# A change to a kernel

A Trainium2 kernel in raw Bass. Each change is traced through the code before it is run; then its result is given, and at the end why.

## The inputs

From the reference program:

~~~python
kernel_name = 'mk_gnn_preln_d2_gnn_r8_27dfb2'
~~~

The reference program's inputs, by name, type and shape:

~~~text
x: float32 [6250, 512]
src: int32 [100000]
dst: int32 [100000]
L0_gnn_W_src: float32 [512, 512]
L0_gnn_b_src: float32 [512]
L0_gnn_W_dst: float32 [512, 512]
L0_gnn_b_dst: float32 [512]
L0_gnn_W_val: float32 [512, 512]
L0_gnn_b_val: float32 [512]
L0_gnn_attn_l: float32 [8, 64]
L0_gnn_attn_r: float32 [8, 64]
L1_gnn_W1: float32 [512, 512]
L1_gnn_b1: float32 [512]
L1_gnn_W2: float32 [512, 512]
L1_gnn_b2: float32 [512]
~~~

## The kernel

This version passes the check below. Parts that the changes do not touch are left out, as marked.

~~~python
import numpy as np
import concourse.bass as bass
from concourse import mybir
from contextlib import ExitStack
F32 = mybir.dt.float32
BF16 = mybir.dt.bfloat16
F16 = mybir.dt.float16
I32 = mybir.dt.int32
ALU = mybir.AluOpType
ACT = mybir.ActivationFunctionType
AX = mybir.AxisListType
ds = bass.ds
P = 128
N, E, D, H = 6250, 100000, 512, 8
F = D // H
KC = D // P
TILES = -(-N // P)
NP = TILES * P
LAST = N - (TILES - 1) * P
J = -(-E // P)
EP = J * P
SLOTS = 8
BANKS = 4
AW = D + H
class Cut:
    def __init__(self, chunks):
        self.chunks = chunks
        self.edges = chunks * P
        self.groups = EP // self.edges
        self.slots = SLOTS // chunks
        unroll = 2 * self.slots
        self.steps = -(-(self.groups + TILES - 1) // unroll) * unroll
        self.blocks = -(-self.steps // P)
GAT, GCN = Cut(2), Cut(1)
UNITS = J // 2
RING = {2: 4, 1: 8}
GE = GAT.edges
GROUPS = GAT.groups
SP = GAT.steps
XL = 8
OS = 8
EARLY_X1 = 20
IDX = 24
PER_IDX = IDX // 2
GPAD = -(-J // IDX) * IDX
LAG = 2
OFFS = 8
MSGS = 3
PAIRS = 3
WB = 12
JB = 17
HB = J // JB
EB = 13
EL_BATCHES = 22
PCOLS = J - EL_BATCHES * EB
PB = -(-PCOLS // P)
Q = 4
ZW = 184
KT = 4
NA = -(-TILES // KT)
EARLY = 6
V1 = 28
HB1 = TILES // 2
HT = 4
ER_LOAD = 104
SB = 7
BIG = 1e38
EPS = 1e-5
SLOPE = 0.2
class Step:
    def __init__(self, k, j, count, inner, turn=None):
        self.k, self.j, self.count, self.inner, self.turn = k, j, count, inner, turn
    def live(self, lag=0):
        return self.inner or 0 <= self.k - lag < self.count
    def past(self, n, lag=0):
        return self.inner or self.k - lag >= n
def pipelined(eng, count, unroll, lag, body, tail=0):
    lo = -(-(lag + unroll) // unroll) * unroll
    hi = lo + (count - tail - lo) // unroll * unroll
    for k in range(lo):
        body(Step(k, k % unroll, count, False, k // unroll))
    if hi > lo:
        with eng.Fori(0, (hi - lo) // unroll) as i:
            for j in range(unroll):
                body(Step(i * unroll + (lo + j), j, count, True, i + lo // unroll))
    for k in range(max(lo, hi), count + lag):
        body(Step(k, k % unroll, count, False, k // unroll))
def build(nc, x, src, dst, W_src, b_src, W_dst, b_dst, W_val, b_val, attn_l, attn_r, W1, b1, W2, b2, out):
    ctx = ExitStack()
    with ctx:
        def sb(name, shape, dt=F32):
            return ctx.enter_context(nc.sbuf_tensor(name, shape, dt))
        def ps(name, shape):
            return ctx.enter_context(nc.psum_tensor(name, shape, F32))
        def sem(name):
            return ctx.enter_context(nc.semaphore(name))
        def dram(name, shape, dt=F32):
            return nc.dram_tensor(name, shape, dt, kind="Internal").ap()
        src_rows = dram("src_rows", [GROUPS, GE], I32)
        dst_rows = dram("dst_rows", [GROUPS, GE], I32)
        el_tab = dram("el_tab", [NP, H])
        er_tab = dram("er_tab", [EP + NP, H])
# ... lines 103 to 106 left out
        low_tab = dram("low_tab", [PB * P, P], F16)
# ... lines 108 to 113 left out
        edge = sb("edge", [P, 2 * J * H])
# ... lines 115 to 117 left out
        ident = sb("ident", [P, P])
# ... lines 119 to 139 left out
        src_flat = sb("src_flat", [P, GCN.steps], I32)
        need_i = [sb(f"need_i{c.chunks}", [P, c.blocks], I32) for c in (GAT, GCN)]
        slotcol_i = [sb(f"slotcol_i{c.chunks}", [P, c.blocks], I32) for c in (GAT, GCN)]
        ends_row = sb("ends_row", [1, UNITS + 1], I32)
        src_group = sb("src_group", [P, GPAD], I32)
        ndrel = [sb(f"ndrel{c.chunks}", [P, c.steps * c.chunks]) for c in (GAT, GCN)]
        slot_i = [sb(f"slot_i{c.chunks}", [1, 8 + c.blocks * P], I32) for c in (GAT, GCN)]
        hist = sb("hist", [P, TILES])
        dinv = sb("dinv", [P, TILES])
        ind = sb("ind", [P, TILES])
        small = sb("small", [P, 8, TILES])
        er_idx = sb("er_idx", [P, TILES], I32)
        el_idx = sb("el_idx", [P, 2, EB], I32)
        el_rows = sb("el_rows", [P, 2, EB * H])
        zeros = el_rows[:, :, :].rearrange("p b n -> p (b n)")[:, 0:ZW]
        sc_rows = sb("sc_rows", [P, SB, H])
        sc_idx = sb("sc_idx", [P, SB], I32)
        row_idx = sb("row_idx", [P, 2, IDX], I32)
        slot_row = [src_flat[0:1, 0:GAT.steps], src_flat[0:1, 0:GCN.steps]]
        need_row = [src_flat[0:1, GAT.steps:GAT.steps + GAT.steps // 2],
                    ndrel[0][0:1, 0:GCN.steps // 2].bitcast(I32)]
        edgecols_i = sb("edgecols_i", [P, 2], I32)
        edgecols = sb("edgecols", [P, 2])
        stepcols = [sb(f"stepcols{c.chunks}", [P, 6, c.blocks]) for c in (GAT, GCN)]
        tail_st = sb("tail_st", [P, 2, H])
        carry = sb("carry", [P, H])
        el = edge[:, 0:J * H].rearrange("p (j h) -> p j h", h=H)
# ... lines 167 to 173 left out
        eler = eler_hots[:, :].rearrange("p (t q) -> p t q", q=2 * H)
# ... lines 175 to 184 left out
        def x1_early(t):
            return early_x1[:, t, :] if t < 8 else rows[:, t - 8, :] if t < 16 else wmat[:, t - 16, 0:D]
        class Region:
            def __init__(self, ap):
                self.ap, self.at = ap, 0
            def __call__(self, n):
                self.at += n
                assert self.at <= self.ap.shape[1]
                return self.ap[:, self.at - n:self.at]
# ... lines 194 to 212 left out
        low_f = part(J)
# ... lines 214 to 231 left out
        ringed = part.at
        halves = [slice(half * (J // 2), (half + 1) * (J // 2)) for half in range(2)]
        b_i = [part(c.blocks * 2 * c.edges).bitcast(I32).rearrange("p (b s e) -> p b s e", b=c.blocks, s=2)
               for c in (GAT, GCN)]
        b_f = part(2 * 2 * GE).rearrange("p (b s e) -> p b s e", b=2, s=2)
        src_far = part(Q * P).bitcast(F16).rearrange("p (b n) -> p b n", b=2)
        el_parts = part(3 * NA * KT * H // 2).bitcast(BF16).rearrange("p (s k h a) -> p s k h a", s=3, k=KT, h=H)
        el_rest = part(TILES * H).rearrange("p (t h) -> p t h", h=H)
        low_T = part(PB * P // 2).bitcast(F16).rearrange("p (b n) -> p b n", n=P)
        def ht_out(slot):
            return rows[:, (4, 5, 0, 1)[slot], :]
        def acc(t):
            return big[:, ds(t * AW, D)]
        def first(t):
            return big[:, ds(t * D, D)]
        mm = [ps("mm0", [P, D]), ps("mm1", [P, D])]
        tr = [ps("tr0", [P, D]), ps("tr1", [P, D])]
        sm = [ps("sm0", [P, D]), ps("sm1", [P, D])]
        hist_ps = ps("hist_ps", [P, D])
        misc = ps("misc", [P, D])
        sum_ps, half_ps = mm + tr, sm + [hist_ps, misc]
# ... lines 253 to 258 left out
        dve_setup, folded = sem("dve_setup"), sem("folded")
        x_in = [sem(f"x_in{c}") for c in range(TILES // XL + 1)]
        stat_set, ln_set, std_set, h_set, h_turned, hT_set, eler_set, eler_sum = map(sem, (
            "stat_set", "ln_set", "std_set", "h_set", "h_turned", "hT_set", "eler_set", "eler_sum"))
        ht_in = x_in[0:HT]
        far_dist, far_set = sem("far_dist"), sem("far_set")
        el_kept, er_zeroed, wval_in, v_sum, v_set, step_of_set = map(sem, (
            "el_kept", "er_zeroed", "wval_in", "v_sum", "v_set", "step_of_set"))
        v_kept = [sem("v_kept0"), sem("v_kept1")]
        el_in = [sem("el_in0"), sem("el_in1")]
        srcdst_in = [sem("srcdst_in0"), sem("srcdst_in1")]
        er_scattered, er_in, w_kept, el_idx_set, sc_idx_set = map(sem, (
            "er_scattered", "er_in", "w_kept", "el_idx_set", "sc_idx_set"))
        el_placed = sem("el_placed")
        w_in = [sem(f"w_in{k}") for k in range(GAT.blocks)]
        dve_prep, pe_prep, hot_set, hot_used, std_deg, er_idx_set, w_exp = map(sem, (
            "dve_prep", "pe_prep", "hot_set", "hot_used", "std_deg", "er_idx_set", "w_exp"))
        w_turned, w_placed, big_zeroed = map(sem, ("w_turned", "w_placed", "big_zeroed"))
        low_kept, src_hot_set, el_summed, a_hot_set, el_masked, el_picked = map(sem, (
            "low_kept", "src_hot_set", "el_summed", "a_hot_set", "el_masked", "el_picked"))
        low_in = [sem(f"low_in{b}") for b in range(4)]
        ht_kept, low_before = low_in, [16 * len(range(n, TILES, HT)) for n in range(HT)]
        gcn_rows_in = [sem(f"gcn_rows_in{u}") for u in range(RING[1])]
# ... lines 282 to 304 left out
                hT_set=sem(f"{n}_hT_set"), summed=sem(f"{n}_summed"), tab_set=sem(f"{n}_tab_set"),
                seeded=sem(f"{n}_seeded"), kept=[sem(f"{n}_kept0"), sem(f"{n}_kept1")]))
        b_in = [sem("b1_in"), sem("b2_in")]
        y_set, out_set = sem("y_set"), sem("out_set")
        x1_in = x_in + [sem(f"x1_in{n}") for n in range(len(x_in), OS)]
        x1_before = [16 + low_before[n] if n < HT else 16 if n < len(x_in) else 0 for n in range(OS)]
        x1_early_in, out_kept = sem("x1_early_in"), sem("out_kept")
        def slot_total(t, par, per=16):
            return (t - par) * (per // 2) + per
        def all_kept(eng, pair, per=16):
            eng.wait_ge(pair[0], per * ((TILES + 1) // 2))
            eng.wait_ge(pair[1], per * (TILES // 2))
        waits_passed = {eng: sem(f"waits_passed_{eng}") for eng in ("pool", "dve")}
        def wait_alone(name, eng, which, value):
            eng.wait_ge(which, value)
            eng.sem_inc(waits_passed[name], 1)
        def on_all(vec):
            return vec.rearrange("(a n) -> a n", a=1).broadcast_to([P, D])
        block = ctx.enter_context(nc.Block())
# ... lines 324 to 326 left out
        def _(dve):
            def did(ins):
                prep[0] += 1
                ins.then_inc(dve_prep, 1)
                dve.wait_ge(dve_prep, prep[0])
            def issue(ins):
                prep[0] += 1
                ins.then_inc(dve_prep, 1)
            def settle():
                dve.wait_ge(dve_prep, prep[0])
            def turned():
                pe_steps[0] += 1
                dve.wait_ge(pe_prep, pe_steps[0])
# ... lines 340 to 344 left out
            for n, c in enumerate((GAT, GCN)):
                dve.wait_ge(firsts_in[n], 32)
                G = c.groups
# ... lines 348 to 437 left out
            def histogram(b, par, begun):
                if begun:
                    dve.wait_ge(hot_used, b - 1)
                dve.tensor_tensor(hot_low[:, par, :, :],
                                  low_f[:, ds(b * JB, JB)].unsqueeze(2).to_broadcast([P, JB, P]),
                                  iota[:, :].unsqueeze(1).to_broadcast([P, JB, P]), ALU.is_equal).then_inc(hot_set, 1)
                dve.tensor_tensor(hot_blk[:, par, :, :],
                                  blk_f[:, ds(b * JB, JB)].unsqueeze(2).to_broadcast([P, JB, TILES]),
                                  iota[:, 0:TILES].unsqueeze(1).to_broadcast([P, JB, TILES]),
                                  ALU.is_equal).then_inc(hot_set, 1)
            def first_layer(s):
                if s.live() and s.j % 2 == 1:
                    histogram(s.turn * 2 + s.j // 2, s.j // 2 % 2, s.inner or s.k >= 4)
                if s.live(2):
                    t, par = s.k - 2, s.j % 2
                    dve.wait_ge(eler_sum, t + 1)
                    dve.tensor_tensor(eler[:, t, :], mm[par][:, 0:2 * H], blr[:, :], ALU.add).then_inc(eler_set, 1)
            pipelined(dve, TILES, 4, 2, first_layer)
            pipelined(dve, HB - HB1, 2, 0, lambda s: histogram(s.k + HB1, s.j, True))
# ... lines 457 to 466 left out
            did(dve.scalar_tensor_tensor(small[:, 5, :], hist[:, :], 0.0, small[:, 3, :], ALU.is_gt, ALU.mult))
            dve.tensor_tensor(er_idx[:, :], small[:, 5, :], small[:, 0, :], ALU.add).then_inc(er_idx_set, 1)
            did(dve.tensor_scalar(ind[:, :], hist[:, :], 0.0, None, ALU.is_gt))
            dve.wait_ge(h_set, TILES)
# ... lines 471 to 477 left out
            whole = TILES // KT
            def split(at, to):
                as_is = lambda ap: ap[:, 0:whole * KT, :].rearrange("p (a k) h -> p a k h", k=KT)
                parts = el_parts[:, at, :, :, :]
                return ((parts[:, :, :, 0:whole].rearrange("p k h a -> p a k h"), as_is(to)),
                        (parts[:, 0, :, whole], to[:, whole * KT, :]))
            did(dve.memset(el_parts[:, :, 1:, :, whole:], 0.0))
            for part, left in enumerate((eler[:, :, 0:H], el_rest, el_rest)):
                for to, value in split(part, left):
                    issue(dve.tensor_copy(to, value))
                settle()
                if part < 2:
                    for (to, value), (_, rest) in zip(split(part, left), split(part, el_rest)):
                        issue(dve.tensor_tensor(rest, value, to, ALU.subtract))
                    settle()
            marks["parts"] = prep[0]
            turned()
            did(dve.tensor_copy(low_T[:, 0:PB, :], misc[:, 0:PB * P].rearrange("p (b n) -> p b n", n=P)))
            marks["low_T"] = prep[0]
            blocks = [(n, c, b) for n, c in enumerate((GAT, GCN)) for b in range(c.blocks)]
            def to_turn(i):
                n, c, b = blocks[i]
                if b == 0:
                    if n == 1:
                        dve.wait_ge(chunks_in, 32)
                    dve.wait_ge(srcdst_in[n], 16 * c.blocks)
                half = b_f[:, i % 2, :, 0:c.edges]
                if n == 1:
                    issue(dve.tensor_copy(half[:, 0, :], b_i[n][:, b, 0, :]))
                issue(dve.tensor_scalar(half[:, 1, :], b_i[n][:, b, 1, :], tile0[n][:, b:b + 1], -1.0,
                                        ALU.subtract, ALU.mult))
                marks[f"block{i}"] = prep[0]
# ... lines 510 to 551 left out
            pipelined(dve, PCOLS // Q, 4, 3, pick)
            dve.wait_ge(el_picked, PCOLS // Q)
            dve.wait_ge(borders_in, 32)
            did(dve.tensor_copy(edgecols[:, :], edgecols_i[:, :]))
# ... lines 556 to 563 left out
            def carries(local, is_max, back):
# ... lines 565 to 585 left out
                did(dve.tensor_copy(carry[:, :], misc[:, 2 * P:2 * P + H]))
            dve.wait_ge(er_in, 16)
            def er_local(h):
                issue(dve.tensor_tensor_scan(top[:, :, h], cont[:, 0:J], er[:, :, h], 0.0, ALU.mult, ALU.add))
# ... lines 590 to 593 left out
            marks["er"] = prep[0]
            def scores(at):
                did(dve.tensor_tensor(el[:, at, :], el[:, at, :], er[:, at, :], ALU.add))
                did(dve.scalar_tensor_tensor(el[:, at, :], el[:, at, :], SLOPE, el[:, at, :], ALU.mult, ALU.max))
            early, late = slice(0, PCOLS), slice(PCOLS, J)
            scores(early)
            for h in range(H):
                issue(dve.tensor_tensor_scan(top[:, early, h], pen[:, early], el[:, early, h], -BIG, ALU.add, ALU.max))
            settle()
            dve.wait_ge(el_placed, EL_BATCHES)
            scores(late)
            def top_local(h):
                issue(dve.tensor_tensor_scan(top[:, late, h], pen[:, late], el[:, late, h], top[:, PCOLS - 1, h:h + 1],
                                             ALU.add, ALU.max))
            carries(top_local, True, False)
            for h in range(H):
                issue(dve.scalar_tensor_tensor(top[:, :, h], pen_head, carry[:, h:h + 1], top[:, :, h], ALU.add, ALU.max))
            settle()
            marks["top"] = prep[0]
            def back_local(h):
                issue(dve.tensor_tensor_scan(top[:, ::-1, h], pen[:, 1:J + 1][:, ::-1], top[:, ::-1, h], -BIG,
                                             ALU.add, ALU.max))
# ... lines 616 to 626 left out
            did(dve.memset(big[:, scanned:ringed], 0.0))
            dve.wait_ge(w_kept, 32)
            for b in range(GAT.blocks):
                n_w = min(P, SP - b * P)
# ... lines 631 to 636 left out
            def load_offs(a, k):
                return nc.values_load_multi_w_load_instructions(
                    a["slot"][0:1, ds(k, OFFS)], engines=(mybir.EngineType.DVE,), min_val=0,
                    max_val=(TILES - 1) * AW, skip_runtime_bounds_check_because="clamped when the table is made")[1]
# ... lines 641 to 674 left out
                def step(s):
                    if s.j % OFFS == 0:
                        offs[0] = load_offs(a, s.k)
                    if s.live(LAG):
                        w, bank = s.k - LAG, (s.j - LAG) % BANKS
                        dve.wait_ge(a["step_sum"], w + 1)
                        if s.past(1, LAG):
                            dve.wait_ge(a["acc_added"], w)
                        o = offs[0][s.j % OFFS]
                        dve.tensor_tensor(big[:, ds(o, D)], big[:, ds(o, D)], sum_ps[bank][:, :], ALU.add).then_inc(a["acc_added"], 1)
# ... lines 685 to 688 left out
            def bank_out(m, s, lag):
                if s.live(lag):
                    t, par = s.k - lag, (s.j - lag) % 2
                    dve.wait_ge(m["turned"], t + 1)
                    if s.past(2, lag):
                        dve.wait_ge(m["summed"], t - 1)
                    dve.tensor_copy(rows[:, 4 + par, :], tr[par][:, :]).then_inc(m["hT_set"], 1)
# ... lines 696 to 736 left out
            def between(s):
                if s.live():
                    t = s.k
                    dve.scalar_tensor_tensor(acc(t), acc(t), dinv[:, ds(t, 1)], bias[:, :],
                                             ALU.mult, ALU.add).then_inc(mids[1]["y_set"], 1)
                bank_out(mids[1], s, 2)
# ... lines 743 to 747 left out
            def finish(s, base, x1):
                if s.live():
                    t = s.k + base
                    dve.scalar_tensor_tensor(acc(t), acc(t), dinv[:, ds(t, 1)], bias[:, :],
                                             ALU.mult, ALU.add).then_inc(y_set, 1)
                if s.live(1):
                    t = s.k - 1 + base
                    dve.wait_ge(y_set, t + 1)
                    dve.scalar_tensor_tensor(acc(t), acc(t), 0.0, x1(s.k - 1, (s.j - 1) % OS),
                                             ALU.max, ALU.add).then_inc(out_set, 1)
            dve.wait_ge(x1_early_in, 16 * EARLY_X1)
            pipelined(dve, EARLY_X1, OS, 1, lambda s: finish(s, 0, lambda k, slot: x1_early(k)))
            def loaded(k, slot):
                dve.wait_ge(x1_in[slot], (k - slot) * (16 // OS) + (16 + x1_before[slot]))
                return gcn_ring[:, slot, :]
            pipelined(dve, TILES - EARLY_X1, OS, 1, lambda s: finish(s, EARLY_X1, loaded))
        @block.sync
        def _(sp):
# ... lines 766 to 776 left out
            def load_firsts(n, c):
                by_group = dst_line.rearrange("(g e) -> g e", e=c.edges)
                with nc.allow_non_contiguous_dma(reason="first and last dst of every group"):
                    for s in range(2):
                        sp.dma_start(g_i[n][s], by_group[:, s * (c.edges - 1):s * (c.edges - 1) + 1].rearrange(
                            "g e -> e g")).then_inc(firsts_in[n], 16)
# ... lines 783 to 797 left out
            sp.dma_start(first(TILES - 1)[0:LAST, :], x[(TILES - 1) * P:N, :]).then_inc(x_in[TILES // XL], 16)
            sp.dma_start(src_flat[:, 0:J], src_rows.rearrange("g e -> (g e)").rearrange("(p j) -> p j", j=J)).then_inc(edges_in, 16)
            sp.wait_ge(folded, 10)
            sp.dma_start(wmat[:, :, 0:D], W_val.rearrange("(k p) n -> p k n", p=P)).then_inc(wval_in, 16)
# ... lines 802 to 812 left out
            sp.dma_start(er_tab[0:EP, :].rearrange("(p j) h -> p (j h)", j=J).rearrange("p (r n) -> p r n", n=ZW),
                         zeros.unsqueeze(1).to_broadcast([P, J * H // ZW, ZW])).then_inc(er_zeroed, 16)
            def keep_ht(s):
                t = s.k
                sp.wait_ge(hT_set, t + 1)
                sp.dma_start(ht_tab[ds(t, 1), :, :].rearrange("a p n -> p (a n)"), ht_out(s.j)).then_inc(ht_kept[s.j], 16)
# ... lines 819 to 821 left out
            whole = GCN.groups // P
            sp.dma_start(b_i[1][:, 0:whole, 0, :], src_chunks[0:whole * P, :].rearrange(
                "(b p) e -> p b e", p=P)).then_inc(chunks_in, 16)
            sp.dma_start(b_i[1][0:GCN.groups - whole * P, whole, 0, :], src_chunks[whole * P:, :]).then_inc(chunks_in, 16)
            sp.wait_ge(eler_set, TILES)
            sp.dma_start(el_tab.rearrange("(t p) h -> p t h", p=P), eler[:, :, 0:H]).then_inc(el_kept, 16)
            for n in range(HT):
                sp.wait_ge(ht_kept[n], 16 * len(range(n, TILES, HT)))
            sp.wait_ge(dve_prep, marks["low_T"])
            sp.dma_start(low_tab.rearrange("(b r) n -> r b n", r=P), low_T[:, :, :]).then_inc(low_kept, 16)
            sp.wait_ge(low_kept, 16)
            def load_tabs(n):
                steps = (GAT, GCN)[n].steps
                sp.wait_ge(ends_kept, 32)
                sp.wait_ge(tabs_kept, 64)
                sp.dma_start(ends_row[:, 0:UNITS], ends_tab[n]).then_inc(tabs_in, 16)
                sp.dma_start(slot_row[n], slot_tab[n].rearrange("b p -> (b p)")[0:steps].rearrange(
                    "(a n) -> a n", a=1)).then_inc(tabs_in, 16)
                with nc.allow_non_contiguous_dma(reason="the count of every second step"):
                    sp.dma_start(need_row[n], need_tab[n].rearrange("b p -> (b p)")[0:steps].rearrange(
                        "(a n two) -> a n two", a=1, two=2)[:, :, 1]).then_inc(tabs_in, 16)
            def load_idx(at, b):
                sp.dma_start(row_idx[:, b, :], src_group[:, ds(at, IDX)]).then_inc(idx_in[b], 16)
            def relay(a, done):
                units, freed, free = a["units"], a["freed"], [None]
                def step(s):
                    g, u = s.k, s.j % units
                    sp.wait_ge(a["rows_in"][u], (g - u) * (32 // units) + (32 + a["rows_before"][u]))
                    sp.sem_inc(a["rows_ready"], 1)
                    if s.j % PER_IDX == 0 and (s.inner or g + PER_IDX < UNITS):
# ... lines 852 to 859 left out
                    if s.past(freed):
                        sp.wait_ge(done, free[0][s.j % 4])
                        sp.sem_inc(a["slot_free"], 1)
                pipelined(sp, UNITS, 2 * PER_IDX, 0, step)
            def load_low(s):
                if s.past(4):
                    sp.wait_ge(src_hot_set, (s.k - 3) * (KT - 1))
                    sp.wait_ge(far_dist, s.k - 3)
                if not s.inner and s.k == ER_LOAD:
                    sp.wait_ge(er_scattered, 16 * TILES)
                    sp.dma_start(er.rearrange("p j h -> p (j h)"),
                                 er_tab[0:EP, :].rearrange("(p j) h -> p (j h)", j=J)).then_inc(er_in, 16)
                sp.dma_start(low_all[:, s.j, :], low_tab[ds(s.k * Q, Q), :].rearrange("q n -> (q n)").rearrange(
                    "(a n) -> a n", a=1).broadcast_to([P, Q * P])).then_inc(low_in[s.j], 16)
            pipelined(sp, PCOLS // Q, 4, 0, load_low, tail=PCOLS // Q - ER_LOAD)
            sp.wait_ge(dve_prep, marks["tables"])
            load_idx(0, 0)
            sp.wait_ge(el_placed, EL_BATCHES)
            load_tabs(0)
            by_part = w_tab.rearrange("g n -> (g n)").rearrange("(p n) -> p n", p=P)
            for half, at in enumerate(halves):
                at = slice(at.start * H, at.stop * H)
                sp.wait_ge(w_exp, half + 1)
                sp.dma_start(by_part[:, at], edge[:, at]).then_inc(w_kept, 16)
            sp.wait_ge(v_sum, TILES)
            sp.dma_start(wmat[:, :, 0:D], W1.rearrange("(k p) n -> p k n", p=P)).then_inc(mids[0]["w_in"], 16)
            relay(agg[0], agg[0]["msg_set"])
            sp.wait_ge(rden_set, 2)
            load_tabs(1)
            def keep_table(m, tab, s, lag):
                if s.live(lag):
                    t, par = s.k - lag, (s.j - lag) % 2
                    sp.wait_ge(m["tab_set"], t + 1)
                    sp.dma_start(tab[ds(t * P, P), :], rows[:, 6 + par, :]).then_inc(m["kept"][par], 16)
# ... lines 894 to 918 left out
            def between(s):
                keep_table(mids[1], h3_tab, s, 0)
# ... lines 921 to 930 left out
            def load_x1(k, slot):
                sp.dma_start(gcn_ring[:, slot, :], x1_tab[ds((k + EARLY_X1) * P, P), :]).then_inc(x1_in[slot], 16)
            for slot in range(OS):
                load_x1(slot, slot)
            def keep_early(s):
                t = s.k
                sp.wait_ge(out_set, t + 1)
                sp.dma_start(out[ds(t * P, P), :], acc(t)).then_inc(out_kept, 16)
            pipelined(sp, EARLY_X1, OS, 0, keep_early)
            def keep_late(s):
                t = s.k + EARLY_X1
                sp.wait_ge(out_set, t + 1)
                if s.inner or t < TILES - 1:
                    sp.dma_start(out[ds(t * P, P), :], acc(t)).then_inc(out_kept, 16)
                else:
                    sp.dma_start(out[t * P:N, :], acc(t)[0:LAST, :]).then_inc(out_kept, 16)
                if s.inner or t + OS < TILES:
                    load_x1(s.k + OS, s.j)
# ... lines 949 to 951 left out
        def _(pool):
# ... lines 953 to 955 left out
            pool.memset(edgecols_i[:, :], -1).then_inc(pad_set, 1)
            pool.memset(zeros, 0.0).then_inc(pad_set, 1)
            pool.memset(ident[:, :], 0.0).then_inc(const_set, 1)
            pool.memset(ones[:, :], 1.0).then_inc(const_set, 1)
            pool.memset(tri[:, :], 1.0).then_inc(const_set, 1)
# ... lines 961 to 974 left out
            for n, c in enumerate((GAT, GCN)):
                pool.wait_ge(dve_prep, marks[f"gidx{n}"])
                for b in range(c.blocks):
                    for s, tab in enumerate((src_rows, dst_rows)):
                        if s == 0:
                            continue
                        by_group = tab if c.chunks == 2 else tab.rearrange("g (c e) -> (g c) e", e=c.edges)
                        pool.indirect_dma_start(b_i[n][:, b, s, :], None, by_group,
                                                bass.IndirectOffsetOnAxis(ap=gidx[n][:, b:b + 1], axis=0)).then_inc(srcdst_in[n], 16)
            pool.wait_ge(el_kept, 16)
            pool.wait_ge(edges_in, 16)
            def batch(s):
                g, b = s.k, s.j
                if s.live():
                    pool.tensor_copy(el_idx[:, b, :], src_flat[:, ds(g * EB + PCOLS, EB)]).then_inc(el_idx_set, 1)
                    wait_alone("pool", pool, el_idx_set, g + 1)
                    for n in range(EB):
                        pool.indirect_dma_start(
                            el_rows[:, b, n * H:(n + 1) * H], None, el_tab,
                            bass.IndirectOffsetOnAxis(ap=el_idx[:, b, n:n + 1], axis=0)).then_inc(el_in[b], 16)
                if s.live(1):
                    g, b = s.k - 1, (s.j - 1) % 2
                    wait_alone("pool", pool, el_in[b], (g - b) * (8 * EB) + 16 * EB)
                    pool.tensor_copy(edge[:, ds(g * (EB * H) + PCOLS * H, EB * H)], el_rows[:, b, :]).then_inc(el_placed, 1)
                    wait_alone("pool", pool, el_placed, g + 1)
            for k in range(EARLY):
                batch(Step(k, k % 2, EL_BATCHES, False))
            pool.wait_ge(er_idx_set, 1)
            pool.wait_ge(er_zeroed, 16)
            for i in range(TILES // SB):
                if i > 0:
                    wait_alone("pool", pool, er_scattered, i * (16 * SB))
                pool.tensor_copy(sc_idx[:, :], er_idx[:, i * SB:(i + 1) * SB]).then_inc(sc_idx_set, 1)
                pool.tensor_copy(sc_rows[:, :, :], eler[:, i * SB:(i + 1) * SB, H:2 * H]).then_inc(sc_idx_set, 1)
                wait_alone("pool", pool, sc_idx_set, i * 2 + 2)
                for n in range(SB):
                    pool.indirect_dma_start(er_tab, bass.IndirectOffsetOnAxis(ap=sc_idx[:, n:n + 1], axis=0),
                                            sc_rows[:, n, :], None).then_inc(er_scattered, 16)
                batch(Step(EARLY + i, (EARLY + i) % 2, EL_BATCHES, False))
            for k in range(EARLY + TILES // SB, EL_BATCHES + 1):
                batch(Step(k, k % 2, EL_BATCHES, False))
            pool.wait_ge(dve_prep, marks["er"])
            pool.memset(big[:, ringed:], 0.0).then_inc(big_zeroed, 1)
            pool.wait_ge(w_kept, 32)
            for b in range(GAT.blocks):
                if b >= 2:
                    pool.wait_ge(w_turned, 4 * (b - 1))
                pool.indirect_dma_start(w_rows[:, b % 2, :], None, w_tab,
                                        bass.IndirectOffsetOnAxis(ap=gidx[0][:, b:b + 1], axis=0)).then_inc(w_in[b], 16)
            def gather(tab, a, ring):
                def step(s):
                    g, u, b = s.k, s.j % a["units"], s.j // PER_IDX
                    if s.past(a["units"]):
                        wait_alone("pool", pool, a["slot_free"], g - a["units"] + 1)
                    if s.j % PER_IDX == 0:
                        wait_alone("pool", pool, idx_in[b], s.turn * 16 + (16 + a["idx_before"][b]))
                    for i in range(2):
                        n = s.j % PER_IDX * 2 + i
                        pool.indirect_dma_start(
                            ring[:, 2 * u + i, :], None, tab,
                            bass.IndirectOffsetOnAxis(ap=row_idx[:, b, n:n + 1], axis=0)).then_inc(a["rows_in"][u], 16)
                pipelined(pool, UNITS, 2 * PER_IDX, 0, step)
            pool.wait_ge(dve_prep, marks["tables"])
            all_kept(pool, v_kept)
            gather(v_tab, agg[0], rows)
            def seed(m, s, lag):
                if s.live(lag):
                    t, par = s.k - lag, (s.j - lag) % 2
                    wait_alone("pool", pool, m["tab_set"], t + 1)
                    pool.tensor_tensor(acc(t), rows[:, 6 + par, :], rows[:, 6 + par, :], ALU.add).then_inc(m["seeded"], 1)
            def residual(s):
                if s.live():
                    t, par = s.k, s.j
                    wait_alone("pool", pool, xr_scaled, t + 1)
                    wait_alone("pool", pool, xb_set, t + 1)
                    pool.tensor_tensor(acc(t), acc(t), rows[:, par, :], ALU.add).then_inc(x1_set, 1)
                if s.live(5):
                    t, par = s.k - 5, (s.j - 5) % 2
                    wait_alone("pool", pool, x1_kept[par], slot_total(t, par))
                seed(mids[0], s, 5)
# ... lines 1055 to 1059 left out
            def between(s):
                seed(mids[1], s, 3)
# ... lines 1062 to 1068 left out
            def load_ht(t, slot):
                act.dma_start(ht_ring[:, slot, :], ht_tab[ds(t, 1), :, :].rearrange("a p n -> p (a n)")).then_inc(ht_in[slot], 16)
# ... lines 1071 to 1093 left out
            def value(s):
                t, par = s.k, s.j % 2
                act.wait_ge(v_sum, t + 1)
                if s.past(2):
                    act.wait_ge(v_kept[par], slot_total(t - 2, par))
                act.activation(rows[:, par, :], sm[par][:, :], ACT.Copy).then_inc(v_set, 1)
                if s.inner or t + HT < TILES:
                    load_ht(t + HT, s.j)
                act.wait_ge(v_set, t + 1)
                act.dma_start(v_tab[ds(t * P, P), :], rows[:, par, :]).then_inc(v_kept[par], 16)
# ... lines 1104 to 1106 left out
            def far(s):
                g, par = s.k, s.j % 2
                act.wait_ge(low_in[s.j], (g - s.j) * 4 + (16 + low_before[s.j]))
                act.activation(src_far[:, par, :], low_all[:, s.j, :], ACT.Abs, bias=far_id[:, 0:1]).then_inc(far_dist, 1)
                act.wait_ge(far_dist, g + 1)
                if s.past(2):
                    act.wait_ge(el_summed, g - 1)
                act.activation(src_hot[:, par, KT - 1, :], src_far[:, par, :], ACT.Relu,
                               bias=ones[:, 0:1], scale=-1.0).then_inc(far_set, 1)
# ... lines 1116 to 1121 left out
            def weights_out(n, b):
                at = ds(n * WB, WB) if isinstance(n, int) and n * WB + WB <= SP or not isinstance(n, int) else slice(n * WB, SP)
                n_w = WB if not isinstance(n, int) else min(WB, SP - n * WB)
                act.activation(w_ps[b][:, 0:n_w, :], w_step[:, at, :], ACT.Copy).then_inc(w_ps_set, 1)
# ... lines 1126 to 1155 left out
            def table_out(m, s, lag):
                if s.live(lag):
                    t, par = s.k - lag, (s.j - lag) % 2
                    act.wait_ge(m["summed"], t + 1)
                    if s.past(2, lag):
                        act.wait_ge(m["seeded"], t - 1)
                        act.wait_ge(m["kept"][par], slot_total(t - 2, par))
                    act.activation(rows[:, 6 + par, :], mm[par][:, :], ACT.Copy).then_inc(m["tab_set"], 1)
# ... lines 1164 to 1178 left out
            def between(s):
                if s.live(1):
                    t, par = s.k - 1, (s.j - 1) % 2
                    act.wait_ge(mids[1]["y_set"], t + 1)
                    if s.past(2, 1):
                        act.wait_ge(mids[1]["turned"], t - 1)
                    act.activation(rows[:, 2 + par, :], acc(t), ACT.Relu,
                                   scale=dinv[:, ds(t, 1)]).then_inc(mids[1]["h_set"], 1)
                table_out(mids[1], s, 3)
# ... lines 1188 to 1190 left out
        def _(pe):
# ... lines 1192 to 1212 left out
            def turn(bank, slot, done):
                for k in range(KC):
                    last = nc.tensor.transpose(bank[:, k * P:(k + 1) * P], rows[:, slot, k * P:(k + 1) * P], ident[:, :])
                last.then_inc(done, 1)
            def product(bank, slot, rhs, done):
                for k in range(KC):
                    last = nc.tensor.matmul(bank, rows[:, slot, k * P:(k + 1) * P], rhs(k), start=(k == 0), stop=(k == KC - 1))
                last.then_inc(done, 1)
            def histogram(b, par):
                pe.wait_ge(hot_set, 2 * b + 2)
                for j in range(JB):
                    first_one = isinstance(b, int) and b == 0 and j == 0
                    last_one = isinstance(b, int) and b == HB - 1 and j == JB - 1
                    last = pe.matmul(hist_ps[:, 0:TILES], hot_low[:, par, j, :], hot_blk[:, par, j, :],
                                     start=first_one, stop=last_one)
                last.then_inc(hot_used, 1)
            def first_layer(s):
                if s.live():
# ... lines 1231 to 1235 left out
                if s.live(1):
# ... lines 1237 to 1240 left out
                    for k in range(KC):
                        last = pe.matmul(mm[slot % 2][:, 0:2 * H], ht_out(slot)[:, k * P:(k + 1) * P], wmat[:, k, D:D + 2 * H],
                                         start=(k == 0), stop=(k == KC - 1))
                    last.then_inc(eler_sum, 1)
                if s.live() and s.j % 2 == 1:
                    histogram(s.turn * 2 + s.j // 2, s.j // 2 % 2)
            pipelined(pe, TILES, HT, 1, first_layer)
            def value(s):
                t, par = s.k, s.j % 2
                pe.wait_ge(ht_in[s.j], (t - s.j) * 4 + 32)
                if s.past(2):
                    pe.wait_ge(v_set, t - 1)
                for k in range(KC):
                    last = pe.matmul(sm[par][:, :], ht_ring[:, s.j, k * P:(k + 1) * P], wmat[:, k, 0:D],
                                     start=(k == 0), stop=(k == KC - 1))
                last.then_inc(v_sum, 1)
            values_done = [HB - HB1]
            def values(n):
                for t in range(values_done[0], values_done[0] + n):
                    value(Step(t, t % HT, TILES, False))
                values_done[0] += n
            def value_and_histogram(s):
                value(s)
                histogram(s.k + HB1, s.j % 2)
            pe.wait_ge(wval_in, 16)
            pipelined(pe, HB - HB1, HT, 0, value_and_histogram, tail=1)
            values(1)
            pe.wait_ge(dve_prep, marks["hist"])
            pe.matmul(misc[:, 0:TILES], ones[:, :], hist[:, :], start=True, stop=True)
            pe.matmul(misc[:, P:P + TILES], tri[:, :], hist[:, :], start=True, stop=True).then_inc(pe_prep, 1)
            values(1)
            pe.wait_ge(dve_prep, marks["low"])
            for b in range(PB):
                last = pe.transpose(misc[:, b * P:(b + 1) * P], low_f[:, b * P:(b + 1) * P], ident[:, :])
            last.then_inc(pe_prep, 1)
            values(2)
            i = 0
            for c in (GAT, GCN):
                for b in range(c.blocks):
                    pe.wait_ge(dve_prep, marks[f"block{i}"])
                    for s in range(1 if c.chunks == 2 else 0, 2):
                        for h in range(c.chunks):
                            last = pe.transpose(tr[i % 2][:, (c.chunks * s + h) * P:(c.chunks * s + h + 1) * P],
                                                b_f[:, i % 2, s, h * P:(h + 1) * P], ident[:, :])
                    last.then_inc(pe_prep, 1)
                    i += 1
                    if i in (4, 8):
                        values(1)
            assert values_done[0] == V1
            def pick(s):
# ... lines 1291 to 1295 left out
                for q in range(Q):
                    for kt in range(KT):
                        for part in range(3):
                            last = pe.matmul(sum_ps[bank][:, q * NA * H:(q + 1) * NA * H],
                                             src_hot[:, par, kt, q * P:(q + 1) * P], el_parts[:, part, kt, :, :],
                                             start=(kt == 0 and part == 0), stop=(kt == KT - 1 and part == 2))
                last.then_inc(el_summed, 1)
            pipelined(pe, PCOLS // Q, 4, 0, pick)
            for n, before in enumerate((3, 9, 5)):
                values(before)
                pe.wait_ge(dve_prep, marks["ends"][n])
                for i in range(2):
                    last = pe.transpose(misc[0:H, i * P:(i + 1) * P], tail_st[:, i, :], ident[:, :])
                last.then_inc(pe_prep, 1)
                pe.wait_ge(dve_prep, marks["carried"][n])
                lo = 1 if n == 2 else 0
                pe.transpose(misc[:, 2 * P:2 * P + H], carry_row[:, 2, lo:lo + P], ident[0:H, 0:H]).then_inc(pe_prep, 1)
            values(TILES - values_done[0])
            for b in range(GAT.blocks):
# ... lines 1315 to 1325 left out
                def step(s):
                    w, bank = s.k, s.j % PAIRS
                    pe.wait_ge(a["onehot_set"], w + 1)
                    pe.wait_ge(w_col_set, w + 1)
                    pe.wait_ge(a["msg_set"], w + 1)
                    if s.past(PAIRS):
                        pe.wait_ge(a["acc_added"], 2 * (w - PAIRS + 1))
                    for n in range(2):
                        for bank_ps, lo, hi in ((sum_ps[bank], 0, AW // 2), (half_ps[bank], AW // 2, AW)):
                            last = pe.matmul(bank_ps[:, 0:hi - lo], onehot[:, s.j % 2, n, :], msgs[:, s.j % MSGS, n, lo:hi],
                                             start=(n == 0), stop=(n == 1))
                    last.then_inc(a["step_sum"], 1)
# ... lines 1338 to 1381 left out
_INS = ["x", "src", "dst", "L0_gnn_W_src", "L0_gnn_b_src", "L0_gnn_W_dst", "L0_gnn_b_dst", "L0_gnn_W_val", "L0_gnn_b_val",
        "L0_gnn_attn_l", "L0_gnn_attn_r", "L1_gnn_W1", "L1_gnn_b1", "L1_gnn_W2", "L1_gnn_b2"]
def kernel(**inputs):
    import concourse.bacc as bacc
    from concourse.bass_utils import run_bass_kernel_spmd as run
    nc = bacc.Bacc("TRN2", target_bir_lowering=False, num_devices=1)
    arrays, args = {}, []
    for name in _INS:
        a = np.ascontiguousarray(inputs[name])
        arrays[name] = a
        args.append(nc.dram_tensor(name, a.shape, mybir.dt.from_np(a.dtype), kind="ExternalInput").ap())
    out = nc.dram_tensor("out", [N, D], F32, kind="ExternalOutput").ap()
    build(nc, *args, out)
    return run(nc, [arrays], core_ids=[0]).results[0]["out"]
~~~

## The check

Each version is built for the chip and then run in the instruction-level simulator with its race detector on. The run must end, and the outputs must be finite and agree with the reference within bounds. A version can fail by a data race, a semaphore race, a deadlock, NaN or inf, wrong values, a read of memory that it has not written, or a refusal by the build. The simulator fills memory that was never written with NaN and refuses most reads of bytes that still belong to an earlier tile. The race detector takes semaphore waits and drains, with what follows from them, as order. Queue order serves between TensorE's matmuls and transposes, except in the row-tile case below; on another engine it does not order a compute instruction's write after an earlier compute instruction's read, whatever the distance. It also counts as data races, when nothing orders them, two engines on one PSUM bank and 32-partition quadrant, reads included; two matmuls from different row tiles of one tiling mode into one bank and quadrant; and two Pool instructions in which different Q7 cores both read or both write the same 16 partitions, the cores being counted from each operand's start partition. A wait on an engine's compute instruction covers its earlier compute instructions. Most reads of SBUF or PSUM bytes last written under another tensor's name are refused, padding included.

## Change 1, to the kernel above

~~~diff
--- before.py
+++ after.py
@@ -50,20 +50,19 @@
 WB = 12
 JB = 17
 HB = J // JB
-EB = 13
-EL_BATCHES = 22
-PCOLS = J - EL_BATCHES * EB
+AHEAD = 8
+GCOLS = 2
+PCOLS = J - GCOLS
 PB = -(-PCOLS // P)
 Q = 4
 ZW = 184
 KT = 4
 NA = -(-TILES // KT)
-EARLY = 6
+EARLY = min(80, GCOLS)
 V1 = 28
 HB1 = TILES // 2
 HT = 4
 ER_LOAD = 104
-SB = 7
 BIG = 1e38
 EPS = 1e-5
 SLOPE = 0.2
@@ -149,11 +148,7 @@
         ind = sb("ind", [P, TILES])
         small = sb("small", [P, 8, TILES])
         er_idx = sb("er_idx", [P, TILES], I32)
-        el_idx = sb("el_idx", [P, 2, EB], I32)
-        el_rows = sb("el_rows", [P, 2, EB * H])
-        zeros = el_rows[:, :, :].rearrange("p b n -> p (b n)")[:, 0:ZW]
-        sc_rows = sb("sc_rows", [P, SB, H])
-        sc_idx = sb("sc_idx", [P, SB], I32)
+        zeros = sb("zeros", [P, ZW])[:, :]
         row_idx = sb("row_idx", [P, 2, IDX], I32)
         slot_row = [src_flat[0:1, 0:GAT.steps], src_flat[0:1, 0:GCN.steps]]
         need_row = [src_flat[0:1, GAT.steps:GAT.steps + GAT.steps // 2],
@@ -238,6 +233,10 @@
         el_parts = part(3 * NA * KT * H // 2).bitcast(BF16).rearrange("p (s k h a) -> p s k h a", s=3, k=KT, h=H)
         el_rest = part(TILES * H).rearrange("p (t h) -> p t h", h=H)
         low_T = part(PB * P // 2).bitcast(F16).rearrange("p (b n) -> p b n", n=P)
+        def low_blocks():
+            whole, rest = divmod(PCOLS, P)
+            blocks = [((misc, hist_ps)[lo // BANKS], lo, min(BANKS, whole - lo), P) for lo in range(0, whole, BANKS)]
+            return blocks + [(sum_ps[0], whole, 1, rest)] * (rest > 0)
         def ht_out(slot):
             return rows[:, (4, 5, 0, 1)[slot], :]
         def acc(t):
@@ -265,11 +264,9 @@
         el_kept, er_zeroed, wval_in, v_sum, v_set, step_of_set = map(sem, (
             "el_kept", "er_zeroed", "wval_in", "v_sum", "v_set", "step_of_set"))
         v_kept = [sem("v_kept0"), sem("v_kept1")]
-        el_in = [sem("el_in0"), sem("el_in1")]
+        el_in = sem("el_in")
         srcdst_in = [sem("srcdst_in0"), sem("srcdst_in1")]
-        er_scattered, er_in, w_kept, el_idx_set, sc_idx_set = map(sem, (
-            "er_scattered", "er_in", "w_kept", "el_idx_set", "sc_idx_set"))
-        el_placed = sem("el_placed")
+        er_scattered, er_in, w_kept = map(sem, ("er_scattered", "er_in", "w_kept"))
         w_in = [sem(f"w_in{k}") for k in range(GAT.blocks)]
         dve_prep, pe_prep, hot_set, hot_used, std_deg, er_idx_set, w_exp = map(sem, (
             "dve_prep", "pe_prep", "hot_set", "hot_used", "std_deg", "er_idx_set", "w_exp"))
@@ -492,7 +489,9 @@
                     settle()
             marks["parts"] = prep[0]
             turned()
-            did(dve.tensor_copy(low_T[:, 0:PB, :], misc[:, 0:PB * P].rearrange("p (b n) -> p b n", n=P)))
+            for bank, lo, n, rows_in in low_blocks():
+                issue(dve.tensor_copy(low_T[0:rows_in, lo:lo + n, :], bank[0:rows_in, 0:n * P].rearrange("p (b n) -> p b n", n=P)))
+            settle()
             marks["low_T"] = prep[0]
             blocks = [(n, c, b) for n, c in enumerate((GAT, GCN)) for b in range(c.blocks)]
             def to_turn(i):
@@ -600,7 +599,7 @@
             for h in range(H):
                 issue(dve.tensor_tensor_scan(top[:, early, h], pen[:, early], el[:, early, h], -BIG, ALU.add, ALU.max))
             settle()
-            dve.wait_ge(el_placed, EL_BATCHES)
+            dve.wait_ge(el_in, 16 * GCOLS)
             scores(late)
             def top_local(h):
                 issue(dve.tensor_tensor_scan(top[:, late, h], pen[:, late], el[:, late, h], top[:, PCOLS - 1, h:h + 1],
@@ -828,8 +827,10 @@
             for n in range(HT):
                 sp.wait_ge(ht_kept[n], 16 * len(range(n, TILES, HT)))
             sp.wait_ge(dve_prep, marks["low_T"])
-            sp.dma_start(low_tab.rearrange("(b r) n -> r b n", r=P), low_T[:, :, :]).then_inc(low_kept, 16)
-            sp.wait_ge(low_kept, 16)
+            by_block = low_tab.rearrange("(b r) n -> r b n", r=P)
+            for bank, lo, n, rows_in in low_blocks():
+                sp.dma_start(by_block[0:rows_in, lo:lo + n, :], low_T[0:rows_in, lo:lo + n, :]).then_inc(low_kept, 16)
+            sp.wait_ge(low_kept, 16 * len(low_blocks()))
             def load_tabs(n):
                 steps = (GAT, GCN)[n].steps
                 sp.wait_ge(ends_kept, 32)
@@ -874,7 +875,7 @@
             pipelined(sp, PCOLS // Q, 4, 0, load_low, tail=PCOLS // Q - ER_LOAD)
             sp.wait_ge(dve_prep, marks["tables"])
             load_idx(0, 0)
-            sp.wait_ge(el_placed, EL_BATCHES)
+            sp.wait_ge(el_in, 16 * GCOLS)
             load_tabs(0)
             by_part = w_tab.rearrange("g n -> (g n)").rearrange("(p n) -> p n", p=P)
             for half, at in enumerate(halves):
@@ -983,36 +984,22 @@
                                                 bass.IndirectOffsetOnAxis(ap=gidx[n][:, b:b + 1], axis=0)).then_inc(srcdst_in[n], 16)
             pool.wait_ge(el_kept, 16)
             pool.wait_ge(edges_in, 16)
-            def batch(s):
-                g, b = s.k, s.j
-                if s.live():
-                    pool.tensor_copy(el_idx[:, b, :], src_flat[:, ds(g * EB + PCOLS, EB)]).then_inc(el_idx_set, 1)
-                    wait_alone("pool", pool, el_idx_set, g + 1)
-                    for n in range(EB):
-                        pool.indirect_dma_start(
-                            el_rows[:, b, n * H:(n + 1) * H], None, el_tab,
-                            bass.IndirectOffsetOnAxis(ap=el_idx[:, b, n:n + 1], axis=0)).then_inc(el_in[b], 16)
-                if s.live(1):
-                    g, b = s.k - 1, (s.j - 1) % 2
-                    wait_alone("pool", pool, el_in[b], (g - b) * (8 * EB) + 16 * EB)
-                    pool.tensor_copy(edge[:, ds(g * (EB * H) + PCOLS * H, EB * H)], el_rows[:, b, :]).then_inc(el_placed, 1)
-                    wait_alone("pool", pool, el_placed, g + 1)
-            for k in range(EARLY):
-                batch(Step(k, k % 2, EL_BATCHES, False))
+            def collect(lo, hi):
+                for n in range(lo, hi):
+                    if n % AHEAD == 0 and n >= 2 * AHEAD:
+                        pool.wait_ge(el_in, 16 * (n - AHEAD))
+                    at = PCOLS + n
+                    pool.indirect_dma_start(el[:, at, :], None, el_tab, bass.IndirectOffsetOnAxis(
+                        ap=src_flat[:, at:at + 1], axis=0)).then_inc(el_in, 16)
+            collect(0, EARLY)
             pool.wait_ge(er_idx_set, 1)
             pool.wait_ge(er_zeroed, 16)
-            for i in range(TILES // SB):
-                if i > 0:
-                    wait_alone("pool", pool, er_scattered, i * (16 * SB))
-                pool.tensor_copy(sc_idx[:, :], er_idx[:, i * SB:(i + 1) * SB]).then_inc(sc_idx_set, 1)
-                pool.tensor_copy(sc_rows[:, :, :], eler[:, i * SB:(i + 1) * SB, H:2 * H]).then_inc(sc_idx_set, 1)
-                wait_alone("pool", pool, sc_idx_set, i * 2 + 2)
-                for n in range(SB):
-                    pool.indirect_dma_start(er_tab, bass.IndirectOffsetOnAxis(ap=sc_idx[:, n:n + 1], axis=0),
-                                            sc_rows[:, n, :], None).then_inc(er_scattered, 16)
-                batch(Step(EARLY + i, (EARLY + i) % 2, EL_BATCHES, False))
-            for k in range(EARLY + TILES // SB, EL_BATCHES + 1):
-                batch(Step(k, k % 2, EL_BATCHES, False))
+            for t in range(TILES):
+                if t % AHEAD == 0 and t >= 2 * AHEAD:
+                    pool.wait_ge(er_scattered, 16 * (t - AHEAD))
+                pool.indirect_dma_start(er_tab, bass.IndirectOffsetOnAxis(ap=er_idx[:, t:t + 1], axis=0),
+                                        eler[:, t, H:2 * H], None).then_inc(er_scattered, 16)
+            collect(EARLY, GCOLS)
             pool.wait_ge(dve_prep, marks["er"])
             pool.memset(big[:, ringed:], 0.0).then_inc(big_zeroed, 1)
             pool.wait_ge(w_kept, 32)
@@ -1270,8 +1257,10 @@
             pe.matmul(misc[:, P:P + TILES], tri[:, :], hist[:, :], start=True, stop=True).then_inc(pe_prep, 1)
             values(1)
             pe.wait_ge(dve_prep, marks["low"])
-            for b in range(PB):
-                last = pe.transpose(misc[:, b * P:(b + 1) * P], low_f[:, b * P:(b + 1) * P], ident[:, :])
+            for bank, lo, n, rows_in in low_blocks():
+                for b in range(n):
+                    at = (lo + b) * P
+                    last = pe.transpose(bank[0:rows_in, b * P:(b + 1) * P], low_f[:, at:at + rows_in], ident[:, :])
             last.then_inc(pe_prep, 1)
             values(2)
             i = 0
~~~

### Trace

1. The hunks, in order.
- Constants: J = 782, so `PCOLS` goes from 496 to 780, `PB` from 4 to 7, `PCOLS // Q` from 124 to 195; `GCOLS` = 2, `EARLY` = 2, `AHEAD` = 8.
- The staging tiles `el_idx`, `el_rows`, `sc_rows`, `sc_idx` go; `zeros` becomes its own tensor.
- `low_blocks()` is new and names the banks `misc`, `hist_ps`, `sum_ps[0]` (= `mm[0]`). `low_T` grows with `PB`.
- Semaphores: a single `el_in`; `el_placed`, `el_idx_set`, `sc_idx_set` go.
- DVE: `low_T` is copied per block from three banks.
- DVE: waits on `el_in` for 32 instead of `el_placed`.
- SP: `low_tab` is stored by several DMAs on `low_kept`.
- SP: waits on `el_in` for 32 before `load_tabs(0)`.
- Pool: `collect` gathers straight into `el`; the scatter loop reads `er_idx` and `eler` directly, with a throttle wait on `er_scattered`.
- PE: transposes of `low_f` go into the three banks.

2. `low_blocks()` by hand. `divmod(780, 128)` = (6, 12). lo = 0 gives (`misc`, 0, 4, 128); lo = 4 gives (`hist_ps`, 4, 2, 128); the rest gives (`mm[0]`, 6, 1, 12). Transpose inputs are `low_f[:, 0:768]` in six blocks and `low_f[:, 768:780]`, inside the 782 columns. Outputs fill `misc[:, 0:512]`, `hist_ps[:, 0:256]`, `mm0[0:12, 0:128]`, each inside its bank and starting at partition 0. The last input has 128 partitions, matching `ident[:, :]`.

3. Is `hist_ps` still being read when PE overwrites it? The DVE read into `hist` lies in lines 457 to 466, left out. PE has passed `pe.wait_ge(dve_prep, marks["hist"])` before it reads `hist`, and then `marks["low"]`; `hist` in SBUF is therefore complete by then. The histogram matmuls precede the transposes in TensorE queue order. Is `mm0` free? Its last DVE reader is `eler[:, t, :] = mm[par] + blr` for t = 48, in `first_layer`, which comes before the histogram tail and the `did` lines; a wait on a later DVE instruction covers it. Other readers of `mm0` are not printed.

4. Later writers of these banks. `pick` writes `sum_ps[bank]`, including `mm0`, after `pe.wait_ge(dve_prep, marks[f"block{i}"])`; those marks are taken after the `low_T` copies are issued, so the wait covers the DVE read of `mm0`. Meanwhile `values(2)` uses `sm`, a different bank.

5. Unwritten bytes. DVE copies `low_T[0:12, 6:7, :]` from `mm0[0:12, 0:128]`, just written. SP stores the same ranges, so rows 0 to 779 of `low_tab` are written. `load_low` reads rows `k*4 .. k*4+3` for k = 0 to 194, ending at row 779. `low_kept` gets three increments of 16 and the wait is 48, the full total, so no partial count meets it.

6. The `load_low` loop: count 195, unroll 4, tail 91. lo = 4, hi = 4 + (195 − 91 − 4)//4·4 = 104. Steps 104 to 194 are static, so `s.k == ER_LOAD` fires once, with `sp.wait_ge(er_scattered, 16 * TILES)` = 784, the total of 49 scatters. `low_in` is not printed in use after this except as `ht_kept`/`far`; the `far` wait `(g - s.j) * 4 + 16 + low_before` is general in g. The rest of `pick` is left out.

7. Space. `low_T` takes 448 words of the region instead of 256; the region's size is in left-out lines, so the `assert` cannot be evaluated. Whole-tensor SBUF use shrinks: `zeros` (736 bytes) replaces `el_rows` (832) and three smaller tiles go. `zeros` is written by `pool.memset(zeros, 0.0)` under its own name before the DMA that reads it; the wait between them is left out and untouched.

8. `collect(0, 2)`. n = 0 and 1 gather into `el[:, 780, :]` and `el[:, 781, :]`, with offsets `src_flat[:, 780:781]` and `[:, 781:782]`, loaded under `edges_in` and with `el_tab` under `el_kept`; both waits stand just above. The throttle needs n ≥ 16 and never fires. `collect(2, 2)` is empty. `el_in` reaches 32, and both waiters ask for 32, the total. The SP wait covers the two gathers' reads of `src_flat`, in columns 780 and 781; `load_tabs(0)` overwrites only columns 0 to 659 of its row 0. The first write to `edge` columns 780 and 781 happens at the point where the first batch began before; `pick` writes columns below 780.

9. Scatter operands. `er_idx` is ordered by `pool.wait_ge(er_idx_set, 1)`, `er_tab` by `er_zeroed`, and `eler` by `el_kept`, which follows `sp.wait_ge(eler_set, TILES)`. `eler[:, t, 8:16]` is contiguous in its last dimension, and a GpSimd-issued indirect DMA may read SBUF. `eler` is a view of `eler_hots`; whichever later writer reuses it formerly had to follow the Pool copies, and now must follow the DMAs. `er_in` follows all 49, but the reusing writer is not printed.

10. The throttle in the scatter loop. It fires at t = 16, 24, 32, 40, 48. At t = 16 the line is `pool.wait_ge(er_scattered, 16 * (t - AHEAD))` = 128, while scatters 0 to 15 are all issued with no wait among them, able to add 256. The old line waited for `i * (16 * SB)`: 112 after 7 DMAs, 224 after 14, always everything issued so far, so exactly one set of increments could meet it. The new value is half of what is in flight. Could order of issue single out DMAs 0 to 7? The Trainium skill, DMA: Bandwidth & Descriptors, states that each of 16 engines posts its own +1, that nothing orders DMAs across engines, and that with several DMAs in flight on one semaphore a later DMA's early completions can fill the count. So 128 can be reached by DMAs 0 to 7, by 8 to 15, or by any mixture. No line between t = 0 and t = 16 separates the two groups. At t = 24 the wait is 256 with 384 issued; at t = 48 it is 640 with 768 issued: the same shape each time.

11. Does data depend on that wait? No buffer is reused after it: each scatter reads its own column, and the consumer waits for 784. The defect is in the wait itself, a value that different increments can meet. A side effect: formerly groups of 7 scatters were separated by full waits; now all scatters are mutually unordered on `er_tab`, and whether their rows are disjoint depends on `er_idx` (`small[:, 0, :]`, left out; `er_tab` has NP extra rows). Seven already ran together, and a collision is not shown by printed lines.

12. Weighing. The PSUM and `low_tab` changes close on the lines in steps 3 to 6. Possible but unshown: the region assert (step 7), reuse of `eler_hots` (step 9), overlap on `er_tab` (step 11). The ambiguous wait at t = 16 follows from printed lines on every schedule and comes before `pick` completes or any output is produced. The forecast is a semaphore race on `er_scattered` at the first throttle wait.

Verdict before the run: it fails with a semaphore race (chance of passing: 14 in 100).

### Result

The version failed with a semaphore race.

~~~text
SemaphoreRace: Pool (I-8267) waits for semaphore $145 er_scattered >= 128, which can be met by Pool (I-8219) (incremented it to 16), Pool (I-8222) (incremented it to 32), Pool (I-8225) (incremented it to 48), Pool (I-8228) (incremented it to 64), Pool (I-8231) (incremented it to 80), Pool (I-8234) (incremented it to 96), Pool (I-8237) (incremented it to 112), Pool (I-8240) (incremented it to 128) and also by Pool (I-8243) (incremented it to 144), Pool (I-8246) (incremented it to 160), Pool (I-8249) (incremented it to 176), Pool (I-8252) (incremented it to 192), Pool (I-8255) (incremented it to 208), Pool (I-8258) (incremented it to 224), Pool (I-8261) (incremented it to 240), Pool (I-8264) (incremented it to 256): on hardware the wait may pass after either.
~~~

## Why change 1 failed

Another version passed the same check. Against the failing version (the hunks that bear on the fault; 2 others are left out):

~~~diff
--- before.py
+++ after.py
@@ -264,9 +264,10 @@
         el_kept, er_zeroed, wval_in, v_sum, v_set, step_of_set = map(sem, (
             "el_kept", "er_zeroed", "wval_in", "v_sum", "v_set", "step_of_set"))
         v_kept = [sem("v_kept0"), sem("v_kept1")]
-        el_in = sem("el_in")
+        el_in = [sem("el_in0"), sem("el_in1")]
         srcdst_in = [sem("srcdst_in0"), sem("srcdst_in1")]
-        er_scattered, er_in, w_kept = map(sem, ("er_scattered", "er_in", "w_kept"))
+        er_in, w_kept = map(sem, ("er_in", "w_kept"))
+        er_scattered = [sem("er_scattered0"), sem("er_scattered1")]
         w_in = [sem(f"w_in{k}") for k in range(GAT.blocks)]
         dve_prep, pe_prep, hot_set, hot_used, std_deg, er_idx_set, w_exp = map(sem, (
             "dve_prep", "pe_prep", "hot_set", "hot_used", "std_deg", "er_idx_set", "w_exp"))
@@ -308,6 +309,11 @@
         x1_early_in, out_kept = sem("x1_early_in"), sem("out_kept")
         def slot_total(t, par, per=16):
             return (t - par) * (per // 2) + per
+        def all_landed(eng, pair, count):
+            for b in range(2):
+                n = sum(1 for k in range(count) if k // AHEAD % 2 == b)
+                if n:
+                    eng.wait_ge(pair[b], 16 * n)
         def all_kept(eng, pair, per=16):
             eng.wait_ge(pair[0], per * ((TILES + 1) // 2))
             eng.wait_ge(pair[1], per * (TILES // 2))
@@ -867,7 +873,7 @@
                     sp.wait_ge(src_hot_set, (s.k - 3) * (KT - 1))
                     sp.wait_ge(far_dist, s.k - 3)
                 if not s.inner and s.k == ER_LOAD:
-                    sp.wait_ge(er_scattered, 16 * TILES)
+                    all_landed(sp, er_scattered, TILES)
                     sp.dma_start(er.rearrange("p j h -> p (j h)"),
                                  er_tab[0:EP, :].rearrange("(p j) h -> p (j h)", j=J)).then_inc(er_in, 16)
                 sp.dma_start(low_all[:, s.j, :], low_tab[ds(s.k * Q, Q), :].rearrange("q n -> (q n)").rearrange(
@@ -987,18 +993,18 @@
             def collect(lo, hi):
                 for n in range(lo, hi):
                     if n % AHEAD == 0 and n >= 2 * AHEAD:
-                        pool.wait_ge(el_in, 16 * (n - AHEAD))
+                        pool.wait_ge(el_in[n // AHEAD % 2], n // (2 * AHEAD) * (16 * AHEAD))
                     at = PCOLS + n
                     pool.indirect_dma_start(el[:, at, :], None, el_tab, bass.IndirectOffsetOnAxis(
-                        ap=src_flat[:, at:at + 1], axis=0)).then_inc(el_in, 16)
+                        ap=src_flat[:, at:at + 1], axis=0)).then_inc(el_in[n // AHEAD % 2], 16)
             collect(0, EARLY)
             pool.wait_ge(er_idx_set, 1)
             pool.wait_ge(er_zeroed, 16)
             for t in range(TILES):
                 if t % AHEAD == 0 and t >= 2 * AHEAD:
-                    pool.wait_ge(er_scattered, 16 * (t - AHEAD))
+                    pool.wait_ge(er_scattered[t // AHEAD % 2], t // (2 * AHEAD) * (16 * AHEAD))
                 pool.indirect_dma_start(er_tab, bass.IndirectOffsetOnAxis(ap=er_idx[:, t:t + 1], axis=0),
-                                        eler[:, t, H:2 * H], None).then_inc(er_scattered, 16)
+                                        eler[:, t, H:2 * H], None).then_inc(er_scattered[t // AHEAD % 2], 16)
             collect(EARLY, GCOLS)
             pool.wait_ge(dve_prep, marks["er"])
             pool.memset(big[:, ringed:], 0.0).then_inc(big_zeroed, 1)
~~~

The fault is `pool.wait_ge(er_scattered, 16 * (t - AHEAD))` in the new scatter loop. It first fires at t = 16 and asks for 128. By then scatters 0 to 15 are issued on one semaphore with no wait among them, worth 256. The message lists them as I-8219 to I-8240 (16 to 128) and I-8243 to I-8264 (144 to 256), with I-8267 the waiter.

The deciding rule is in the message: either set may meet the wait. The Trainium skill, DMA: Bandwidth & Descriptors, agrees that with several DMAs in flight on one semaphore, later completions can fill the count. The passing kernel waited for `i * (16 * SB)`, everything issued so far.

The repair makes `er_scattered` a pair indexed by `t // AHEAD % 2`. The waits become 128, 128, 256, 256, 384 at t = 16, 24, 32, 40, 48, each the full amount issued on that semaphore. `all_landed(sp, er_scattered, TILES)` waits for 400 and 384, together 784. This cures the ambiguity.

On a chip the early pass would only loosen the throttle, since no printed buffer is reused behind it and the reader of `er_tab` waits for the total; likely only the checker objects (not run on a chip).

The trace in hindsight. Step 10 decided it: 128 asked against 256 issued at t = 16, as the message shows. Step 11 holds in "all scatters are mutually unordered": each throttle wait asks for 128 less than has been issued, so none of them singles out a scatter that must have landed. Steps 3, 7, 9 and 11 rested on left-out lines. The version built, which settles the region `assert`. The passing version keeps the bank reuse and the direct reads of `eler`, so those doubts raised nothing in the simulator.

To carry over. When a loop of DMAs gains a throttle wait, compare the waited value with everything issued on that semaphore at that point; a value below the total can be met by different DMAs unless the uncounted increments are ordered after the counted ones or other waits already show the waiter that the counted ones have landed, so without either, as here, a wait for one of several unordered groups in flight together needs that group on its own semaphore.
